# A change to a kernel

A Trainium2 kernel in Tile for eight cores. Each change is traced through the code before it is run; then its result is given, and at the end why.

## The inputs

From the reference program:

~~~python
kernel_name = 'mk_flamingo_gated_d1_seqx_r4_0b10ec'
~~~

The reference program's inputs, by name, type and shape, before any split over the cores:

~~~text
x: bfloat16 [32, 100, 512]
ctx_2048: bfloat16 [32, 361, 512]
mask_BxS2_ff1: bfloat16 [32, 361]
g_xattn: bfloat16 [1]
g_ffn: bfloat16 [1]
L0_xattn_Wq: bfloat16 [512, 512]
L0_xattn_bq: bfloat16 [512]
L0_xattn_Wk: bfloat16 [512, 512]
L0_xattn_bk: bfloat16 [512]
L0_xattn_Wv: bfloat16 [512, 512]
L0_xattn_bv: bfloat16 [512]
L0_xattn_Wqf: bfloat16 [64, 32]
L0_xattn_Wkf: bfloat16 [64, 32]
L0_xattn_Wo: bfloat16 [512, 512]
L0_xattn_bo: bfloat16 [512]
L0_ffn_w_norm: bfloat16 [512]
L0_ffn_w_gv: bfloat16 [4096, 512]
L0_ffn_w_out: bfloat16 [512, 2048]
~~~

## The kernel

This version passes the check below.

~~~python
from concourse import mybir
import concourse.bass as bass
from concourse.masks import make_identity
from concourse.kernels.custom_comms.mesh import tile_mesh_allgather_device
ALL = ("core_a", "core_b", "hbm")
ACT = mybir.ActivationFunctionType
OP = mybir.AluOpType
AX = mybir.AxisListType
ET = mybir.EngineType
GROUPS = [list(range(8))]
MAGIC = 12582912.0
def input_shard_spec():
    return {
        "x": (ALL, None, None),
        "ctx_2048": (ALL, None, None),
        "mask_BxS2_ff1": (ALL, None),
        "L0_ffn_w_gv": (ALL, None),
        "L0_ffn_w_out": (None, ALL),
    }
class Plan:
    CROSS = 0.2
    EXTRA = {"PE": 0.0, "A": 0.0, "D": 0.4, "P": 0.0}
    def __init__(self, banks):
        self.ops, self.banks = {}, banks
    def add(self, name, engs, deps, fn, banks=0, frees=(), rel=0.0, lat=0.0, bias=0.0):
        assert name not in self.ops, name
        self.ops[name] = dict(engs=engs, deps=list(deps), fn=fn, banks=banks, frees=list(frees), rel=rel, lat=lat,
                              bias=bias)
    def run(self, start):
        ops = self.ops
        users = {n: [] for n in ops}
        for n, o in ops.items():
            for d in o["deps"]:
                users[d].append(n)
        rank = {}
        def path(n):
            if n not in rank:
                o = ops[n]
                rank[n] = min(o["engs"].values()) + o["lat"] + self.CROSS + max((path(u) for u in users[n]), default=0)
            return rank[n]
        for n in ops:
            path(n)
        free, done, slots, first, log = {}, {}, [], {}, []
        waiting = dict(ops)
        while waiting:
            cand = []
            for n, o in waiting.items():
                if any(d not in done for d in o["deps"]):
                    continue
                best = None
                base = o["rel"]
                for k in range(o["banks"]):
                    i = len(slots) + k - self.banks
                    if i >= 0:
                        base = None if slots[i] is None else max(base, slots[i])
                        if base is None:
                            break
                if base is None:
                    continue
                for e, dur in o["engs"].items():
                    t = max(base, free.get(e, start))
                    for d in o["deps"]:
                        de, dt = done[d]
                        t = max(t, dt + (0 if de == e else self.CROSS) + ops[d]["lat"])
                    cost = t + dur + self.EXTRA[e]
                    if best is None or cost < best[0]:
                        best = (cost, t, e, t + dur)
                cand.append((best[1], -(rank[n] + o["bias"]), n, best[2], best[3]))
            assert cand, sorted(waiting)
            t0, e0 = min((c[0], c[3]) for c in cand)
            t, _, n, e, end = min((c for c in cand if c[3] == e0 and c[0] <= t0 + 0.1), key=lambda c: c[1])
            o = waiting.pop(n)
            done[n], free[e] = (e, end), end
            if o["banks"]:
                first[n] = len(slots)
                slots += [None] * o["banks"]
            for f, k in o["frees"]:
                slots[first[f] + k] = end
            log.append((n, e, t, end))
            o["fn"](e)
        return log
def kernel(tc, ins, outs):
    nc = tc.nc
    bf, f32 = mybir.dt.bfloat16, mybir.dt.float32
    out = outs[0]
    NB, SQ, SK = 4, 100, 361
    ST = [(0, 121), (121, 120), (241, 120)]
    row0 = [0, SK, 2 * SK, 4 * SK - 368]
    off = [b * SK - row0[b] for b in range(NB)]
    with tc.sbuf_pool(name="const", bufs=1) as cp, tc.sbuf_pool(name="work", bufs=2) as wp, tc.psum_pool(
        name="ps", bufs=8
    ) as pp, tc.manual_schedule(engines={ET.PE, ET.Activation, ET.DVE, ET.Pool, ET.SP}):
        def psum(shape, dt=f32):
            return pp.tile(shape, dt, name="ps", tag="ps")
        mm = nc.tensor.matmul
        wz = cp.tile([128, 512], bf, name="wz")
        nc.vector.memset(wz[:], 0.0)
        identf = cp.tile([128, 128], f32, name="identf")
        make_identity(nc, identf[:])
        ident = cp.tile([128, 128], bf, name="ident")
        nc.vector.tensor_copy(ident[:], identf[:])
        pw = psum([128, 512])
        for _ in range(8):
            mm(pw[:], lhsT=wz[:, 0:128], rhs=wz[:], start=True, stop=True)
        cf = ins["ctx_2048"][:, :, :].rearrange("b s d -> (b s) d")
        wkvq = cp.tile([128, 3, 4, 512], bf, name="wkvq", tag="S2")
        wkT, wvT, wqT = wkvq[:, 0], wkvq[:, 1], wkvq[:, 2]
        woT = cp.tile([128, 4, 512], bf, name="woT")
        wraw = cp.tile([128, 6, 512], bf, name="wraw")
        ctxa = cp.tile([128, NB, 4, 368], bf, name="ctxa", tag="S1")
        ctxT = [ctxa[:, b] for b in range(NB)]
        xt = cp.tile([SQ, NB, 512], bf, name="xt")
        brow = cp.tile([8, 128], bf, name="brow")
        wf4 = cp.tile([64, 2, 4, 32], bf, name="wf4")
        g2 = cp.tile([128, 2], bf, name="g2")
        mrow = cp.tile([4, SK], bf, name="mrow")
        bvb = cp.tile([128, 8, 32], bf, name="bvb")
        bo_b = cp.tile([SQ, 512], bf, name="bo_b")
        wn_b = cp.tile([SQ, 512], bf, name="wn_b")
        nc.scalar.dma_start(out=g2[:, 0:1], in_=ins["g_xattn"][None, :].to_broadcast([128, 1]))
        nc.scalar.dma_start(out=g2[:, 1:2], in_=ins["g_ffn"][None, :].to_broadcast([128, 1]))
        wkn = cp.tile([128, 4, 512], bf, name="wkn", tag="ev0")
        nc.scalar.dma_start(out=wkn[:], in_=ins["L0_xattn_Wk"][:, :].rearrange("(o p) c -> p o c", p=128))
        nc.sync.dma_start_transpose(ctxT[0], cf[row0[0] : row0[0] + 368, :])
        nc.gpsimd.dma_start(out=brow[0:4, :], in_=ins["L0_xattn_bq"][:].rearrange("(c p) -> c p", p=128))
        nc.gpsimd.dma_start(out=brow[4:8, :], in_=ins["L0_xattn_bk"][:].rearrange("(c p) -> c p", p=128))
        for i, k in enumerate(("L0_xattn_Wqf", "L0_xattn_Wkf")):
            nc.gpsimd.dma_start(out=wf4[:, i], in_=ins[k][:, None, :].to_broadcast([64, 4, 32]))
        nc.sync.dma_start_transpose(ctxT[1], cf[row0[1] : row0[1] + 368, :])
        nc.sync.dma_start_transpose(wvT, ins["L0_xattn_Wv"][:, :])
        nc.sync.dma_start(out=xt[:], in_=ins["x"][:, :, :].rearrange("b s d -> s b d"))
        nc.sync.dma_start_transpose(wraw[:, 0:4, :], ins["L0_ffn_w_gv"][:, :])
        bvv = ins["L0_xattn_bv"][:].rearrange("(g h e) -> h g e", h=2, e=32)
        for hh in range(2):
            nc.sync.dma_start(out=bvb[64 * hh : 64 * hh + 64], in_=bvv[hh : hh + 1].to_broadcast([64, 8, 32]))
        nc.sync.dma_start(out=bo_b[:], in_=ins["L0_xattn_bo"][None, :].to_broadcast([SQ, 512]))
        nc.sync.dma_start_transpose(wraw[:, 4:6, :], ins["L0_ffn_w_out"][:, :])
        nc.sync.dma_start_transpose(wqT, ins["L0_xattn_Wq"][:, :])
        nc.sync.dma_start_transpose(ctxT[2], cf[row0[2] : row0[2] + 368, :])
        nc.sync.dma_start_transpose(ctxT[3], cf[row0[3] : row0[3] + 368, :])
        nc.sync.dma_start_transpose(woT[:], ins["L0_xattn_Wo"][:, :])
        nc.sync.dma_start(out=wn_b[:], in_=ins["L0_ffn_w_norm"][None, :].to_broadcast([SQ, 512]))
        nc.gpsimd.dma_start(out=mrow[:], in_=ins["mask_BxS2_ff1"][:, :])
        onesf = cp.tile([128, 128], f32, name="onesf")
        nc.gpsimd.memset(onesf[:], 1.0)
        mhalf = cp.tile([128, 4], f32, name="mhalf")
        nc.gpsimd.memset(mhalf[:], -0.5)
        lnc = cp.tile([SQ, 2, 2], f32, name="lnc")
        for i, v in enumerate((1.0, 1.0 + 1e-5, 1e-5, 1e-10)):
            nc.gpsimd.memset(lnc[:, i // 2, i % 2 : i % 2 + 1], v)
        magic = cp.tile([128, 1], f32, name="magic")
        nc.gpsimd.memset(magic[:], MAGIC)
        bds = [cp.tile([128, 128], bf, name=f"bd{i}") for i in range(2)]
        nc.gpsimd.memset(bds[0][:], 0.0)
        nc.gpsimd.memset(bds[1][:], 0.0)
        bdq, bdk = bds
        mcol = cp.tile([128, NB, 3], f32, name="mcol")
        nc.gpsimd.memset(mcol[:], 0.0)
        bcol = cp.tile([128, 8], f32, name="bcol")
        valla = cp.tile([121, NB, 3, 16, 33], bf, name="valla", tag="S0")
        vall = [valla[:, b] for b in range(NB)]
        tg = cp.tile([128, 2], f32, name="tg")
        nc.scalar.activation(tg[:], g2[:], ACT.Tanh)
        junk = cp.tile([128, 1], f32, name="junk")
        nc.scalar.activation(junk[:], identf[:, 0:1], ACT.Silu)
        xq = cp.tile([128, 16, NB * SQ], bf, name="xq", tag="S3")
        xnT, qT, qpT = xq[:, 0:4], xq[:, 4:8], xq[:, 8:16]
        kvs_all = [cp.tile([128, 8, 33], bf, name=f"kvs{b}") for b in range(NB)]
        xb = [cp.tile([SQ, 512], f32, name=f"xb{b}") for b in range(NB)]
        x1 = xb
        hqT = [cp.tile([128, 4, 200], bf, name=f"hqT{h}") for h in range(2)]
        um = [cp.tile([128, 4, 200], f32, name=f"um{h}") for h in range(2)]
        dsc = [cp.tile([SQ, 2], f32, name=f"dsc{h}") for h in range(2)]
        ws = cp.tile([128, 2], f32, name="ws")
        wsr = cp.tile([128, 2], f32, name="wsr")
        s127 = cp.tile([128, 2], f32, name="s127")
        G = cp.tile([128, 8, 6, 512], bf, name="G")
        xa = cp.tile([SQ, NB, 512], bf, name="xa", tag="ev0")
        mv1 = cp.tile([SQ, NB, 2], f32, name="mv1")
        rs1 = cp.tile([SQ, NB], f32, name="rs1")
        asum = cp.tile([128, 2], f32, name="asum")
        tgbo = cp.tile([SQ, 512], f32, name="tgbo")
        T = {}
        def tl(key, make):
            if key not in T:
                T[key] = make()
            return T[key]
        ENG = {"A": nc.scalar, "D": nc.vector, "P": nc.gpsimd}
        plan = Plan(8)
        add = plan.add
        def ident_bias(e, o_, i_, bias):
            if e == "A":
                nc.scalar.activation(o_, i_, ACT.Identity, bias=bias)
            else:
                nc.vector.tensor_scalar(o_, i_, bias, None, op0=OP.add)
        def relu(e, o_, i_):
            if e == "A":
                nc.scalar.activation(o_, i_, ACT.Relu)
            else:
                nc.vector.tensor_scalar(o_, i_, 0.0, None, op0=OP.max)
        def copy(e, o_, i_):
            if e == "A":
                nc.scalar.activation(o_, i_, ACT.Copy)
            else:
                nc.vector.tensor_copy(o_, i_)
        R4, R3 = range(4), range(3)
        BB = 5.0
        def k_mm(b, o, cs=R4):
            ctx = ctxT[b][:, :, off[b] : off[b] + SK]
            if cs[0] == 0:
                T["Kp", b, o] = psum([128, SK])
            for c in cs:
                mm(T["Kp", b, o][:], lhsT=wkT[:, c, o * 128 : (o + 1) * 128], rhs=ctx[:, c, :], start=c == 0, stop=c == 3)
        def k_ev(b, o, e):
            kT = tl(("kT", b), lambda: wp.tile([128, 4, SK], bf, name="kT", tag="kT"))
            ident_bias(e, kT[:, o, :], T["Kp", b, o][:], bcol[:, 4 + o : 5 + o])
        def v_mm(b, j):
            s0, ns = ST[j]
            p = T["Vp", b, j] = psum([128, 512])
            for c in R4:
                mm(p[0:ns, :], lhsT=ctxT[b][:, c, off[b] + s0 : off[b] + s0 + ns], rhs=wvT[:, c, :], start=c == 0, stop=c == 3)
        def v_ev(b, j, e):
            ns = ST[j][1]
            o_ = vall[b][0:ns, j, :, 0:32]
            i_ = T["Vp", b, j][0:ns, :].rearrange("p (h e) -> p h e", e=32)
            if e == "A":
                nc.scalar.activation(o_, i_, ACT.Copy, scale=mcol[0:ns, b, j : j + 1])
            else:
                nc.vector.tensor_scalar(o_, i_, mcol[0:ns, b, j : j + 1], None, op0=OP.mult)
        def f_mm(b, j):
            s0, ns = ST[j]
            kT = T["kT", b]
            ps2 = T["Fp", b, j] = [psum([128, 4, 128]) for _ in range(2)]
            for c in R4:
                for i in range(2):
                    mm(
                        ps2[i][0:ns, c, :], lhsT=kT[64 * i : 64 * i + 64, c, s0 : s0 + ns],
                        rhs=bdk[64 * i : 64 * i + 64, :], start=True, stop=True,
                    )
        def f_ev(b, j, i, e):
            ns = ST[j][1]
            kp = tl(("kp", b, j), lambda: wp.tile([121, 4, 2, 128], bf, name="kp", tag=f"kp{j}"))
            relu(e, kp[0:ns, :, i, :], T["Fp", b, j][i][0:ns])
        def kv_mm(b):
            p = T["KVp", b] = psum([128, 8, 33])
            for g in range(8):
                for j, (s0, ns) in enumerate(ST):
                    for hh in range(2):
                        mm(
                            p[64 * hh : 64 * hh + 64, g, :],
                            lhsT=T["kp", b, j][0:ns, g // 2, g % 2, 64 * hh : 64 * hh + 64],
                            rhs=vall[b][0:ns, j, 2 * g + hh, :], start=j == 0, stop=j == 2,
                        )
        def kv_ev(b):
            p = T["KVp", b]
            tmp = wp.tile([128, 8, 32], f32, name="kvt", tag="kvt")
            nc.vector.tensor_tensor(tmp[:], p[:, :, 32:33].to_broadcast([128, 8, 32]), bvb[:], op=OP.mult)
            nc.vector.tensor_tensor(kvs_all[b][:, :, 0:32], p[:, :, 0:32], tmp[:], op=OP.add)
            nc.vector.tensor_copy(kvs_all[b][:, :, 32:33], p[:, :, 32:33])
        def s_bias():
            p = T["sp", 0] = psum([128, 8], bf)
            nc.tensor.transpose(p[:], brow[:], ident[0:8, 0:8])
        def s_feat(i):
            p = T["sp", 1 + i] = psum([128, 64], bf)
            nc.tensor.transpose(p[:], wf4[:, i].rearrange("f a d -> f (a d)"), ident[0:64, 0:64])
        def s_feat_ev(i):
            for a in R4:
                nc.vector.tensor_copy(
                    bds[i][32 * a : 32 * a + 32, 64 * (a % 2) : 64 * (a % 2) + 64],
                    T["sp", 1 + i][32 * a : 32 * a + 32, :],
                )
        def s_mask():
            p = T["sp", 3] = psum([128, 3, 4], bf)
            for j, (s0, ns) in enumerate(ST):
                nc.tensor.transpose(p[0:ns, j, :], mrow[:, s0 : s0 + ns], ident[0:4, 0:4])
        def s_mask_ev():
            for j, (s0, ns) in enumerate(ST):
                nc.vector.tensor_copy(mcol[0:ns, :, j], T["sp", 3][0:ns, j, :])
        def s_mask_col(b):
            nc.gpsimd.tensor_copy(vall[b][:, :, :, 32], mcol[0:121, b, :].unsqueeze(2).to_broadcast([121, 3, 16]))
        add("SB", {"PE": 0.1}, [], lambda e: s_bias(), banks=1, rel=14.0, bias=150)
        add("SBE", {"D": 0.1}, ["SB"], lambda e: nc.vector.tensor_copy(bcol[:], T["sp", 0][:]), frees=[("SB", 0)], bias=150)
        for i in (1, 0):
            add(f"SF{i}", {"PE": 0.08}, [], lambda e, i=i: s_feat(i), banks=1, rel=14.0, bias=140)
            add(f"SFE{i}", {"D": 0.4}, [f"SF{i}"], lambda e, i=i: s_feat_ev(i), frees=[(f"SF{i}", 0)], bias=120 + 10 * i)
        add("SM", {"PE": 0.1}, [], lambda e: s_mask(), banks=1, rel=14.0, bias=130)
        add("SME", {"D": 0.25}, ["SM"], lambda e: s_mask_ev(), frees=[("SM", 0)], bias=110)
        for b in R4:
            add(f"SMC{b}", {"P": 0.3}, ["SME"], lambda e, b=b: s_mask_col(b), bias=50)
        KREL, VREL = [13.0, 15.8, 27.2, 28.8], [17.9, 17.9, 27.2, 28.8]
        def wk_tr(c):
            p = T["wtp", c] = psum([128, 4, 128], bf)
            for o in R4:
                nc.tensor.transpose(p[:, o, :], wkn[:, o, c * 128 : (c + 1) * 128], ident[:])
        for c in R4:
            add(f"WT{c}", {"PE": 0.42}, [], lambda e, c=c: wk_tr(c), banks=1, rel=13.0, bias=160 - c)
            add(
                f"WTE{c}", {"D": 0.33}, [f"WT{c}"],
                lambda e, c=c: copy(e, wkT[:, c, :].rearrange("p (o k) -> p o k", o=4), T["wtp", c][:]),
                frees=[(f"WT{c}", 0)], bias=160 - c,
            )
        for c in R4:
            for o in R4:
                add(
                    f"K0{o}" if c == 3 else f"K0{o}c{c}", {"PE": 0.15}, [f"WTE{c}"] + ([f"K0{o}c{c-1}"] if c else []),
                    lambda e, o=o, c=c: k_mm(0, o, (c,)), banks=0 if c else 1, rel=13.4, bias=100,
                )
        for b in R4:
            hb = -BB * b
            for o in R4:
                if b > 0:
                    add(f"K{b}{o}", {"PE": 0.74}, [], lambda e, b=b, o=o: k_mm(b, o), banks=1, rel=KREL[b], bias=hb)
                add(
                    f"KE{b}{o}", {"A": 0.45, "D": 0.5}, [f"K{b}{o}", "SBE"] + ([f"F{b-2}{j}" for j in R3] if b > 1 else []),
                    lambda e, b=b, o=o: k_ev(b, o, e), frees=[(f"K0{o}c0" if b == 0 else f"K{b}{o}", 0)], bias=hb,
                )
            for j in R3:
                add(f"V{b}{j}", {"PE": 1.06}, [], lambda e, b=b, j=j: v_mm(b, j), banks=1, rel=VREL[b], bias=hb)
                add(
                    f"VE{b}{j}", {"A": 0.57, "D": 0.67}, [f"V{b}{j}", "SME"], lambda e, b=b, j=j: v_ev(b, j, e),
                    frees=[(f"V{b}{j}", 0)], bias=hb,
                )
                add(
                    f"F{b}{j}", {"PE": 0.33}, ["SFE1"] + [f"KE{b}{o}" for o in R4], lambda e, b=b, j=j: f_mm(b, j), banks=2, bias=hb
                )
                for i in range(2):
                    add(
                        f"FE{b}{j}{i}", {"A": 0.48, "D": 0.6}, [f"F{b}{j}"] + ([f"KV{b-2}"] if b > 1 else []),
                        lambda e, b=b, j=j, i=i: f_ev(b, j, i, e), frees=[(f"F{b}{j}", i)], bias=hb,
                    )
            add(
                f"KV{b}", {"PE": 0.95}, [f"SMC{b}"] + [f"FE{b}{j}{i}" for j in R3 for i in range(2)] + [f"VE{b}{j}" for j in R3],
                lambda e, b=b: kv_mm(b), banks=1, bias=hb,
            )
            add(f"KVE{b}", {"D": 0.9}, [f"KV{b}"], lambda e, b=b: kv_ev(b), frees=[(f"KV{b}", 0)], bias=hb)
        def l1_stats(b):
            st = wp.tile([128, 6], f32, name="st", tag="st")
            nc.vector.bn_stats(st[0:SQ], xt[:, b, :])
            nc.vector.bn_aggr(mv1[:, b, :], st[0:SQ])
        def l1_pow():
            ve = cp.tile([SQ, NB], f32, name="ve1")
            nc.gpsimd.tensor_scalar(ve[:], mv1[:, :, 1], 1e-5, None, op0=OP.add)
            nc.gpsimd.tensor_tensor(rs1[:], ve[:], mhalf[0:SQ, :], op=OP.pow)
        def l1_app(b):
            nc.vector.tensor_scalar(
                xa[:, b, :], xt[:, b, :], mv1[:, b, 0:1], rs1[:, b : b + 1], op0=OP.subtract, op1=OP.mult
            )
        def tr4(key, src, b):
            p = T[key, b] = psum([128, 4, SQ], bf)
            for c in R4:
                nc.tensor.transpose(p[:, c, :], src[:, c * 128 : (c + 1) * 128], ident[0:SQ, 0:SQ])
        for b in R4:
            add(f"LS{b}", {"D": 0.8}, [], lambda e, b=b: l1_stats(b), rel=19.1)
        add("LP", {"P": 1.2}, [f"LS{b}" for b in R4], lambda e: l1_pow())
        for b in R4:
            add(f"LA{b}", {"D": 0.33}, ["LP"], lambda e, b=b: l1_app(b))
            add(f"LT{b}", {"PE": 0.21}, [f"LA{b}"], lambda e, b=b: tr4("xp", xa[:, b, :], b), banks=1)
            add(
                f"LE{b}", {"A": 0.385, "D": 0.4}, [f"LT{b}"],
                lambda e, b=b: copy(e, xnT[:, :, b * SQ : (b + 1) * SQ], T["xp", b][:]), frees=[(f"LT{b}", 0)],
            )
        def q_mm(o):
            p = T["Qp", o] = psum([128, 400])
            for c in R4:
                mm(p[:], lhsT=wqT[:, c, o * 128 : (o + 1) * 128], rhs=xnT[:, c, :], start=c == 0, stop=c == 3)
        def qf_mm(o):
            ps2 = T["QFp", o] = [psum([128, 400]) for _ in range(2)]
            for i in range(2):
                mm(
                    ps2[i][:], lhsT=bdq[64 * i : 64 * i + 64, :], rhs=qT[64 * i : 64 * i + 64, o, :],
                    start=True, stop=True,
                )
        for o in R4:
            add(f"Q{o}", {"PE": 0.82}, [f"LE{b}" for b in R4], lambda e, o=o: q_mm(o), banks=1, rel=25.7)
            add(
                f"QE{o}", {"A": 0.48, "D": 0.5}, [f"Q{o}"],
                lambda e, o=o: ident_bias(e, qT[:, o, :], T["Qp", o][:], bcol[:, o : o + 1]), frees=[(f"Q{o}", 0)],
            )
            add(f"QF{o}", {"PE": 0.25}, [f"QE{o}", "SFE0"], lambda e, o=o: qf_mm(o), banks=2)
            for i in range(2):
                add(
                    f"QFE{o}{i}", {"A": 0.385, "D": 0.48}, [f"QF{o}"],
                    lambda e, o=o, i=i: relu(e, qpT[:, 2 * o + i, :], T["QFp", o][i][:]), frees=[(f"QF{o}", i)],
                )
        def w_abs():
            absj = cp.tile([128, 4, 512], bf, name="absj", tag="ev1")
            nc.scalar.activation(absj[:], wraw[:, 0:4, :], ACT.Abs, accum_out=asum[:, 0:1])
        def w_abs2():
            nc.vector.tensor_reduce(
                asum[:, 1:2], wraw[:, 4:6, :].rearrange("p c o -> p (c o)"), axis=AX.X, op=OP.add,
                apply_absolute_value=True,
            )
        def w_sum():
            p = T["wp"] = psum([128, 2])
            mm(p[:], lhsT=onesf[:], rhs=asum[:], start=True, stop=True)
        sml = cp.tile([128, 2], f32, name="sml")
        smg = cp.tile([128, 8, 2], f32, name="smg")
        def w_scale():
            ssum = cp.tile([128, 2], f32, name="ssum")
            nc.vector.tensor_reduce(ssum[:], smg[:].rearrange("p r f -> p f r"), axis=AX.X, op=OP.add)
            nc.vector.tensor_scalar(ws[:, 0:1], ssum[:, 0:1], 1.0 / (4096 * 512), 1e-5, op0=OP.mult, op1=OP.max)
            nc.vector.tensor_scalar(ws[:, 1:2], ssum[:, 1:2], 1.0 / (2048 * 512), 1e-5, op0=OP.mult, op1=OP.max)
            nc.vector.reciprocal(wsr[:], ws[:])
        def w_quant(i):
            sl = (slice(0, 4), slice(4, 6))[i]
            wa = tl("wa", lambda: cp.tile([128, 6, 512], bf, name="wa", tag="ev1"))[:, sl]
            nc.vector.tensor_scalar(wa, wraw[:, sl], wsr[:, i : i + 1], 192.0, op0=OP.mult, op1=OP.add)
            nc.vector.tensor_scalar(wa, wa, 191.0, 193.0, op0=OP.max, op1=OP.min)
            nc.vector.tensor_scalar(wraw[:, sl], wa, -192.0, None, op0=OP.add)
        def w_s127():
            nc.vector.tensor_scalar(s127[:, 0:1], ws[:, 0:1], 127.0, None, op0=OP.mult)
            nc.vector.tensor_scalar(s127[:, 1:2], ws[:, 1:2], tg[:, 1:2], 1.0 / 127.0, op0=OP.mult, op1=OP.mult)
        def w_gather():
            with tc.collective(replica_groups=GROUPS, shared_outs=[G[:]], sems=2) as cc:
                incs = []
                for i, sl in enumerate((slice(0, 4), slice(4, 6))):
                    incs.append(cc.remote_dma_broadcast_einops(
                        G[:, :, sl, :].rearrange("p r c o -> p r (c o)"),
                        wraw[:, sl].rearrange("p c o -> p (c o)"), remote_sem=cc.sems[i], repeat="R p f -> S p R f",
                    ))
                for i, sl in enumerate((slice(0, 4), slice(4, 6))):
                    cc.wait_inc(cc.sems[i], incs[i], acquire=[G[:, :, sl, :]])
        add("WA", {"A": 1.9}, [], lambda e: w_abs(), rel=21.0)
        add("WB", {"D": 1.15}, [], lambda e: w_abs2(), rel=23.7)
        add("WS", {"PE": 0.05}, ["WA", "WB"], lambda e: w_sum(), banks=1)
        add("WSE", {"D": 0.07}, ["WS"], lambda e: nc.vector.tensor_copy(sml[:], T["wp"][:]), frees=[("WS", 0)])
        add(
            "WX", {"P": 0.9}, ["WSE"],
            lambda e: tile_mesh_allgather_device(tc, smg[:], sml[:], "R p f -> S p R f", replica_groups=GROUPS),
            rel=30.7, lat=2.5,
        )
        add("WC", {"D": 0.58}, ["WX"], lambda e: w_scale(), bias=20)
        add("WQ0", {"D": 2.1}, ["WC"], lambda e: w_quant(0), bias=-20)
        add("WQ1", {"D": 1.35}, ["WC"], lambda e: w_quant(1), bias=-20)
        add("WG", {"P": 0.9}, ["WQ0", "WQ1"], lambda e: w_gather(), lat=13.0, bias=20)
        add("WGO", {"P": 0.01}, ["WG"], lambda e: None, lat=5.0)
        add("WK", {"D": 0.2}, ["WC"], lambda e: w_s127())
        def nd_mm(b):
            ps2 = T["NDp", b] = [psum([128, 8, 33]) for _ in range(2)]
            for g in range(8):
                for hh in range(2):
                    mm(
                        ps2[hh][0:SQ, g, :], lhsT=qpT[64 * hh : 64 * hh + 64, g, b * SQ : (b + 1) * SQ],
                        rhs=kvs_all[b][64 * hh : 64 * hh + 64, g, :], start=True, stop=True,
                    )
        def nd_ev(b):
            ps2 = T["NDp", b]
            dn = wp.tile([SQ, 2, 8], f32, name="dn", tag="dn")
            rc = wp.tile([SQ, 2, 8], f32, name="rc", tag="rc")
            for hh in range(2):
                nc.vector.tensor_scalar(dn[:, hh, :], ps2[hh][0:SQ, :, 32], 1e-8, None, op0=OP.add)
            nc.vector.reciprocal(rc[:], dn[:])
            att = T["att", b] = wp.tile([SQ, 8, 2, 32], bf, name="att", tag="att")
            for hh in range(2):
                nc.vector.tensor_tensor(
                    att[:, :, hh, :], ps2[hh][0:SQ, :, 0:32], rc[:, hh, :].unsqueeze(2).to_broadcast([SQ, 8, 32]),
                    op=OP.mult,
                )
        def at_ev(b, e):
            attT = T["attT", b] = wp.tile([128, 4, SQ], bf, name="attT", tag="attT")
            copy(e, attT[:], T["ap", b][:])
        def o_mm(b):
            p = T["Op", b] = psum([128, 512])
            for c in R4:
                mm(p[0:SQ, :], lhsT=T["attT", b][:, c, :], rhs=woT[:, c, :], start=c == 0, stop=c == 3)
        def o_ev(b):
            nc.vector.scalar_tensor_tensor(
                x1[b][:], T["Op", b][0:SQ, :], tg[0:SQ, 0:1], xb[b][:], op0=OP.mult, op1=OP.add
            )
            st = wp.tile([128, 6], f32, name="st", tag="st")
            mv = T["mv", b] = wp.tile([128, 2], f32, name="mv", tag="mv", bufs=4)
            nc.vector.bn_stats(st[0:SQ], x1[b][:])
            nc.vector.bn_aggr(mv[0:SQ], st[0:SQ])
            sc = T["sc", b] = wp.tile([SQ, 8], f32, name="sc", tag="sc", bufs=4)
            nc.vector.scalar_tensor_tensor(
                sc[:, 0:2], lnc[:, 0, :], mv[0:SQ, 1:2], lnc[:, 1, :], op0=OP.mult, op1=OP.add
            )
        def ln_pow(b):
            sc = T["sc", b]
            nc.gpsimd.tensor_tensor(sc[:, 2:4], sc[:, 0:2], mhalf[0:SQ, 0:2], op=OP.pow)
        def ln_y(b):
            sc = T["sc", b]
            y = T["y", b] = wp.tile([SQ, 512], f32, name="y", tag="y")
            nc.vector.scalar_tensor_tensor(
                y[:], x1[b][:], T["mv", b][0:SQ, 0:1], wn_b[:], op0=OP.subtract, op1=OP.mult
            )
            nc.vector.tensor_reduce(sc[:, 4:5], y[:], axis=AX.X, op=OP.max, apply_absolute_value=True)
        def ln_sc(b):
            sc = T["sc", b]
            nc.vector.tensor_scalar(sc[:, 5:6], sc[:, 4:5], sc[:, 3:4], 1e-5, op0=OP.mult, op1=OP.max)
            nc.vector.reciprocal(sc[:, 6:7], sc[:, 5:6])
            nc.vector.tensor_scalar(sc[:, 6:7], sc[:, 6:7], sc[:, 3:4], 127.0, op0=OP.mult, op1=OP.mult)
        def ln_q(b, e):
            y, sc = T["y", b], T["sc", b]
            if e == "A":
                nc.scalar.activation(y[:], y[:], ACT.Identity, bias=magic[0:SQ], scale=sc[:, 6:7])
            else:
                nc.vector.tensor_scalar(y[:], y[:], sc[:, 6:7], MAGIC, op0=OP.mult, op1=OP.add)
        def ln_hq(b):
            hq = T["hq", b] = wp.tile([SQ, 512], bf, name="hq", tag="hq")
            nc.vector.tensor_scalar(T["sc", b][:, 7:8], T["sc", b][:, 5:6], 1.0 / 127.0, None, op0=OP.mult)
            nc.vector.tensor_scalar(hq[:], T["y", b][:], MAGIC, T["sc", b][:, 7:8], op0=OP.subtract, op1=OP.mult)
        def res_sc(b):
            rr = T["rr", b] = wp.tile([SQ, 2], f32, name="rr", tag="rr", bufs=4)
            nc.gpsimd.tensor_tensor(rr[:, 1:2], T["sc", b][:, 2:3], tg[0:SQ, 1:2], op=OP.mult)
            nc.gpsimd.tensor_tensor(rr[:, 0:1], rr[:, 1:2], T["mv", b][0:SQ, 0:1], op=OP.mult)
            nc.gpsimd.tensor_scalar(rr[:, 0:1], rr[:, 0:1], -1.0, 0.0, op0=OP.mult, op1=OP.add)
            nc.gpsimd.tensor_scalar(rr[:, 1:2], rr[:, 1:2], 1.0, 1.0, op0=OP.add, op1=OP.mult)
        def res_ev(b, e):
            rr = T["rr", b]
            if e == "A":
                nc.scalar.activation(x1[b][:], x1[b][:], ACT.Identity, bias=rr[:, 0:1], scale=rr[:, 1:2])
            else:
                nc.vector.tensor_scalar(x1[b][:], x1[b][:], rr[:, 1:2], rr[:, 0:1], op0=OP.mult, op1=OP.add)
        add(
            "XB", {"P": 0.7}, [],
            lambda e: nc.gpsimd.tensor_scalar(tgbo[:], bo_b[:], tg[0:SQ, 0:1], 0.0, op0=OP.mult, op1=OP.add), rel=18.0,
            bias=-60,
        )
        for b in R4:
            hb = -BB * b
            add(
                f"XB{b}", {"P": 1.15}, ["XB"],
                lambda e, b=b: nc.gpsimd.tensor_tensor(xb[b][:], xt[:, b, :], tgbo[:], op=OP.add), rel=21.9, bias=-30 + hb,
            )
            add(
                f"ND{b}", {"PE": 0.45}, [f"KVE{b}"] + [f"QFE{o}{i}" for o in R4 for i in range(2)],
                lambda e, b=b: nd_mm(b), banks=2, bias=hb,
            )
            add(
                f"NDE{b}", {"D": 1.26}, [f"ND{b}"] + ([f"AT{b-2}"] if b > 1 else []), lambda e, b=b: nd_ev(b),
                frees=[(f"ND{b}", 0), (f"ND{b}", 1)], bias=hb,
            )
            add(
                f"AT{b}", {"PE": 0.21}, [f"NDE{b}"],
                lambda e, b=b: tr4("ap", T["att", b][:].rearrange("p g h e -> p (g h e)"), b), banks=1, bias=hb,
            )
            add(
                f"ATE{b}", {"A": 0.385, "D": 0.4}, [f"AT{b}"] + ([f"O{b-2}"] if b > 1 else []),
                lambda e, b=b: at_ev(b, e), frees=[(f"AT{b}", 0)], bias=hb,
            )
            add(f"O{b}", {"PE": 1.06}, [f"ATE{b}"], lambda e, b=b: o_mm(b), banks=1, rel=31.0, bias=hb)
            add(f"OE{b}", {"D": 1.75}, [f"O{b}", f"XB{b}"], lambda e, b=b: o_ev(b), frees=[(f"O{b}", 0)], bias=hb)
            add(f"LNP{b}", {"P": 0.65}, [f"OE{b}"], lambda e, b=b: ln_pow(b), bias=hb + 30)
            add(f"LNY{b}", {"D": 1.42}, [f"OE{b}"] + ([f"HQ{b-2}"] if b > 1 else []), lambda e, b=b: ln_y(b), bias=hb)
            add(f"LNS{b}", {"D": 0.52}, [f"LNP{b}", f"LNY{b}"], lambda e, b=b: ln_sc(b), bias=hb + 1)
            add(f"LNQ{b}", {"A": 0.71, "D": 0.45}, [f"LNS{b}"], lambda e, b=b: ln_q(b, e), bias=hb + 2)
            add(
                f"HQ{b}", {"D": 0.58}, [f"LNQ{b}"] + ([f"HT{b-2}"] if b > 1 else []), lambda e, b=b: ln_hq(b), bias=hb + 2
            )
            add(f"FR{b}", {"P": 0.8}, [f"LNP{b}"], lambda e, b=b: res_sc(b), bias=hb - 10)
            add(f"FRE{b}", {"A": 0.71, "D": 0.46}, [f"FR{b}", f"LNY{b}"], lambda e, b=b: res_ev(b, e), bias=hb - 10)
            add(f"HT{b}", {"PE": 0.21}, [f"HQ{b}"], lambda e, b=b: tr4("hp", T["hq", b][:], b), banks=1, bias=hb + 2)
            add(
                f"HTE{b}", {"A": 0.385, "D": 0.4}, [f"HT{b}"],
                lambda e, b=b: copy(e, hqT[b // 2][:, :, (b % 2) * SQ : (b % 2) * SQ + SQ], T["hp", b][:]),
                frees=[(f"HT{b}", 0)], bias=hb + 2,
            )
        def gv_mm(h, t2):
            ps2 = T["gp", h, t2] = [psum([128, 2, 200]), psum([128, 2, 200])]
            for ph, r0 in zip(ps2, (4, 0)):
                for i in range(2):
                    t = 2 * t2 + i
                    for c in R4:
                        mm(
                            ph[:, i, :], lhsT=G[:, r0 + t // 4, c, (t % 4) * 128 : (t % 4) * 128 + 128],
                            rhs=hqT[h][:, c, :], start=c == 0, stop=c == 3,
                        )
        def gv_silu(h, t2):
            sg = T["sg", h, t2] = wp.tile([128, 2, 200], f32, name="sg", tag="sg")
            nc.scalar.activation(sg[:], T["gp", h, t2][0][:], ACT.Silu, scale=ws[:, 0:1])
        def u_tile(h):
            return tl(("us", h), lambda: cp.tile([128, 16, 200], f32, name=f"u{h}", tag=("S1", "S0")[h]))
        def uq_tile():
            return tl("uqa", lambda: cp.tile([128, 2, 16, 200], bf, name="uqa", tag="S2"))
        def gv_mul(h, t2):
            us = u_tile(h)
            nc.vector.tensor_tensor(
                us[:, 2 * t2 : 2 * t2 + 2, :], T["gp", h, t2][1][:], T["sg", h, t2][:], op=OP.mult
            )
        UT = [(0, 4), (4, 8), (8, 12), (12, 14), (14, 16)]
        def u_max(h, q):
            us = u_tile(h)
            a0, a1 = UT[q]
            d = min(q, 3)
            nc.vector.tensor_reduce(
                um[h][:, d, :], us[:, a0:a1, :].rearrange("p t k -> p k t"), axis=AX.X, op=OP.max,
                apply_absolute_value=True,
            )
            if q > 0:
                nc.vector.tensor_tensor(um[h][:, 0, :], um[h][:, 0, :], um[h][:, d, :], op=OP.max)
        def us_a(h):
            p = T["up", h] = psum([128, 2, 128])
            for i in range(2):
                nc.tensor.transpose(p[0:SQ, i, :], um[h][:, 0, i * SQ : (i + 1) * SQ], identf[:])
        def us_b(h):
            sc = wp.tile([SQ, 3, 2], f32, name="sc2", tag="sc2")
            nc.vector.tensor_reduce(sc[:, 0, :], T["up", h][0:SQ], axis=AX.X, op=OP.max)
            nc.vector.tensor_scalar(sc[:, 1, :], sc[:, 0, :], ws[0:SQ, 0:1], 1e-5, op0=OP.mult, op1=OP.max)
            nc.vector.reciprocal(sc[:, 2, :], sc[:, 1, :])
            dg = T["dg", h] = wp.tile([SQ, 2, SQ], f32, name="dg", tag="dg")
            for i in range(2):
                nc.vector.tensor_scalar(
                    dg[:, i, :], identf[0:SQ, 0:SQ], sc[:, 2, i : i + 1], s127[0:SQ, 0:1], op0=OP.mult, op1=OP.mult
                )
            nc.vector.tensor_scalar(dsc[h][:], sc[:, 1, :], s127[0:SQ, 1:2], None, op0=OP.mult)
        def us_c(h):
            p = T["sbp", h] = psum([128, 200])
            mm(p[:], lhsT=onesf[0:SQ, :], rhs=T["dg", h][:].rearrange("p i k -> p (i k)"), start=True, stop=True)
        def us_e(h, e):
            sb = T["sb", h] = wp.tile([128, 200], f32, name="sb", tag="sb")
            copy(e, sb[:], T["sbp", h][:])
        UP = [(0, 2), (2, 4), (4, 8), (8, 12), (12, 16)]
        def u_mul(h, q, e):
            us = u_tile(h)
            t0, t1 = UP[q]
            v = us[:, t0:t1, :]
            ENG[e].tensor_tensor(v, v, T["sb", h][:].unsqueeze(1).to_broadcast([128, t1 - t0, 200]), op=OP.mult)
        def u_rnd(h, q):
            us, uq = u_tile(h), uq_tile()
            t0, t1 = UP[q]
            nc.vector.tensor_scalar(uq[:, h, t0:t1, :], us[:, t0:t1, :], MAGIC, MAGIC, op0=OP.add, op1=OP.subtract)
        def out_mm(h, i, q):
            if q == 0:
                T["fp", h, i] = psum([128, 512])
            p = T["fp", h, i]
            for t in range(*UP[q]):
                mm(
                    p[0:SQ, :], lhsT=uq_tile()[:, h, t, i * SQ : (i + 1) * SQ], rhs=G[:, t // 2, 4 + t % 2, :],
                    start=t == 0, stop=t == 15,
                )
        def x2_ev(h, i):
            b = 2 * h + i
            x2 = T["x2", b] = wp.tile([SQ, 512], bf, name="x2", tag="x2", bufs=4)
            nc.vector.scalar_tensor_tensor(
                x2[:], T["fp", h, i][0:SQ, :], dsc[h][:, i : i + 1], x1[b][:], op0=OP.mult, op1=OP.add
            )
        def send(b):
            if b < 2:
                ev = cp.tile([SQ, 8, 512], bf, name=f"ev{b}", tag=f"ev{b}")[:]
            else:
                ev = tl("evb", lambda: cp.tile([SQ, 2, 8, 512], bf, name="evb", tag="S3"))[:, b - 2]
            tile_mesh_allgather_device(tc, ev, T["x2", b][:], "R p f -> S p R f", replica_groups=GROUPS)
            nc.sync.dma_start(out=out[:, :, :].rearrange("(r b) s d -> b s r d", b=NB)[b], in_=ev)
        for h in range(2):
            hb = -30.0 * h - 20
            clear = [f"K3{o}" for o in R4] + [f"V3{j}" for j in R3] + [f"Q{o}" for o in R4]
            for t in range(8):
                add(
                    f"GV{h}{t}", {"PE": 1.65}, [f"HTE{2*h}", f"HTE{2*h+1}", "WG"], lambda e, h=h, t=t: gv_mm(h, t),
                    banks=2, bias=hb - 0.1 * t,
                )
                add(
                    f"GS{h}{t}", {"A": 0.48}, [f"GV{h}{t}"] + ([f"GM{h}{t-2}"] if t > 1 else ([] if h == 0 else [f"GM0{6+t}"])),
                    lambda e, h=h, t=t: gv_silu(h, t), frees=[(f"GV{h}{t}", 0)], bias=hb,
                )
                add(
                    f"GM{h}{t}", {"D": 0.49}, [f"GS{h}{t}"] + (clear if h == 0 else ["KV3"]),
                    lambda e, h=h, t=t: gv_mul(h, t), frees=[(f"GV{h}{t}", 1)], bias=hb,
                )
            for q in range(5):
                add(
                    f"UM{h}{q}", {"D": (1.1 if q else 0.78) if q < 3 else 0.75},
                    [f"GM{h}{t}" for t in range(UT[q][0] // 2, UT[q][1] // 2)] + ([f"UM{h}{q-1}"] if q else []),
                    lambda e, h=h, q=q: u_max(h, q), bias=hb,
                )
            add(f"UA{h}", {"PE": 0.25}, [f"UM{h}4"], lambda e, h=h: us_a(h), banks=1, bias=hb)
            add(f"UB{h}", {"D": 1.55}, [f"UA{h}", "WK"], lambda e, h=h: us_b(h), frees=[(f"UA{h}", 0)], bias=hb)
            add(f"UC{h}", {"PE": 0.41}, [f"UB{h}"], lambda e, h=h: us_c(h), banks=1, bias=hb)
            add(f"UE{h}", {"A": 0.22, "D": 0.22}, [f"UC{h}"], lambda e, h=h: us_e(h, e), frees=[(f"UC{h}", 0)], bias=hb)
            for q in range(5):
                w = (UP[q][1] - UP[q][0]) / 4
                add(f"UQ{h}{q}", {"D": 0.07 + 0.84 * w, "P": 0.07 + 1.77 * w}, [f"UE{h}"], lambda e, h=h, q=q: u_mul(h, q, e), bias=hb - 0.1 * q)
                add(f"UR{h}{q}", {"D": 0.07 + 0.43 * w}, [f"UQ{h}{q}"] + clear, lambda e, h=h, q=q: u_rnd(h, q), bias=hb - 0.1 * q)
            for i in range(2):
                b = 2 * h + i
                for q in range(5):
                    add(
                        f"OM{b}{q}", {"PE": 0.263 * (UP[q][1] - UP[q][0])}, [f"UR{h}{q}", "WGO"] + ([f"OM{b}{q-1}"] if q else []),
                        lambda e, h=h, i=i, q=q: out_mm(h, i, q), banks=0 if q else 1, bias=(0.0, -120.0, -50.0, -70.0)[b],
                    )
                add(f"X2{b}", {"D": 0.67}, [f"OM{b}4", f"FRE{b}"], lambda e, h=h, i=i: x2_ev(h, i), frees=[(f"OM{b}0", 0)], bias=hb)
                add(f"SD{b}", {"P": 0.5}, [f"X2{b}"] + (["XB0"]), lambda e, b=b: send(b), lat=7.0, bias=hb)
        plan.run(13.0)
~~~

## The check

Each version is built for the chip and then run in the instruction-level simulator with its race detector on. The run must end, and the outputs must be finite and agree with the reference within bounds. A version can fail by a data race, a semaphore race, a deadlock, NaN or inf, wrong values, a read of memory that it has not written, or a refusal by the build. The simulator fills memory that was never written with NaN and refuses most reads of bytes that still belong to an earlier tile. Tile gives a tile its slot at its first write; tiles of one tag take their slots in the order in which the code first writes them, while other ready work may be reordered; a deadlock over slots is found when the kernel is built. The race detector takes semaphore waits and drains, with what follows from them, as order. Queue order serves between TensorE's matmuls and transposes, except in the row-tile case below; on another engine it does not order a compute instruction's write after an earlier compute instruction's read, whatever the distance. It also counts as data races, when nothing orders them, two engines on one PSUM bank and 32-partition quadrant, reads included; two matmuls from different row tiles of one tiling mode into one bank and quadrant; and two Pool instructions in which different Q7 cores both read or both write the same 16 partitions, the cores being counted from each operand's start partition. A wait on an engine's compute instruction covers its earlier compute instructions. Most reads of SBUF or PSUM bytes last written under another tensor's name are refused, padding included.

## Change 1, to the kernel above

~~~diff
--- before.py
+++ after.py
@@ -1,6 +1,8 @@
 from concourse import mybir
 import concourse.bass as bass
 from concourse.masks import make_identity
+from concourse.kernels.custom_comms.operand import DstId, remote_transfer
+from concourse.libnrt import PhysicalAddress, get_dma_mask_from_physical, logical_to_physical_core_id
 from concourse.kernels.custom_comms.mesh import tile_mesh_allgather_device
 ALL = ("core_a", "core_b", "hbm")
 ACT = mybir.ActivationFunctionType
@@ -100,7 +102,7 @@
         ident = cp.tile([128, 128], bf, name="ident")
         nc.vector.tensor_copy(ident[:], identf[:])
         pw = psum([128, 512])
-        for _ in range(8):
+        for _ in range(11):
             mm(pw[:], lhsT=wz[:, 0:128], rhs=wz[:], start=True, stop=True)
         cf = ins["ctx_2048"][:, :, :].rearrange("b s d -> (b s) d")
         wkvq = cp.tile([128, 3, 4, 512], bf, name="wkvq", tag="S2")
@@ -148,8 +150,9 @@
         lnc = cp.tile([SQ, 2, 2], f32, name="lnc")
         for i, v in enumerate((1.0, 1.0 + 1e-5, 1e-5, 1e-10)):
             nc.gpsimd.memset(lnc[:, i // 2, i % 2 : i % 2 + 1], v)
-        magic = cp.tile([128, 1], f32, name="magic")
-        nc.gpsimd.memset(magic[:], MAGIC)
+        magic = cp.tile([128, 2], f32, name="magic")
+        nc.gpsimd.memset(magic[:, 0:1], MAGIC)
+        nc.gpsimd.memset(magic[:, 1:2], -MAGIC)
         bds = [cp.tile([128, 128], bf, name=f"bd{i}") for i in range(2)]
         nc.gpsimd.memset(bds[0][:], 0.0)
         nc.gpsimd.memset(bds[1][:], 0.0)
@@ -478,12 +481,13 @@
         def ln_pow(b):
             sc = T["sc", b]
             nc.gpsimd.tensor_tensor(sc[:, 2:4], sc[:, 0:2], mhalf[0:SQ, 0:2], op=OP.pow)
-        def ln_y(b):
-            sc = T["sc", b]
+        def ln_y(b, e):
             y = T["y", b] = wp.tile([SQ, 512], f32, name="y", tag="y")
-            nc.vector.scalar_tensor_tensor(
+            ENG[e].scalar_tensor_tensor(
                 y[:], x1[b][:], T["mv", b][0:SQ, 0:1], wn_b[:], op0=OP.subtract, op1=OP.mult
             )
+        def ln_max(b):
+            sc, y = T["sc", b], T["y", b]
             nc.vector.tensor_reduce(sc[:, 4:5], y[:], axis=AX.X, op=OP.max, apply_absolute_value=True)
         def ln_sc(b):
             sc = T["sc", b]
@@ -493,7 +497,7 @@
         def ln_q(b, e):
             y, sc = T["y", b], T["sc", b]
             if e == "A":
-                nc.scalar.activation(y[:], y[:], ACT.Identity, bias=magic[0:SQ], scale=sc[:, 6:7])
+                nc.scalar.activation(y[:], y[:], ACT.Identity, bias=magic[0:SQ, 0:1], scale=sc[:, 6:7])
             else:
                 nc.vector.tensor_scalar(y[:], y[:], sc[:, 6:7], MAGIC, op0=OP.mult, op1=OP.add)
         def ln_hq(b):
@@ -542,8 +546,12 @@
             add(f"O{b}", {"PE": 1.06}, [f"ATE{b}"], lambda e, b=b: o_mm(b), banks=1, rel=31.0, bias=hb)
             add(f"OE{b}", {"D": 1.75}, [f"O{b}", f"XB{b}"], lambda e, b=b: o_ev(b), frees=[(f"O{b}", 0)], bias=hb)
             add(f"LNP{b}", {"P": 0.65}, [f"OE{b}"], lambda e, b=b: ln_pow(b), bias=hb + 30)
-            add(f"LNY{b}", {"D": 1.42}, [f"OE{b}"] + ([f"HQ{b-2}"] if b > 1 else []), lambda e, b=b: ln_y(b), bias=hb)
-            add(f"LNS{b}", {"D": 0.52}, [f"LNP{b}", f"LNY{b}"], lambda e, b=b: ln_sc(b), bias=hb + 1)
+            add(
+                f"LNY{b}", {"D": 0.73}, [f"OE{b}"] + ([f"HQ{b-2}"] if b > 1 else []), lambda e, b=b: ln_y(b, e),
+                bias=hb,
+            )
+            add(f"LNM{b}", {"D": 0.68}, [f"LNY{b}"], lambda e, b=b: ln_max(b), bias=hb + 0.5)
+            add(f"LNS{b}", {"D": 0.52}, [f"LNP{b}", f"LNM{b}"], lambda e, b=b: ln_sc(b), bias=hb + 1)
             add(f"LNQ{b}", {"A": 0.71, "D": 0.45}, [f"LNS{b}"], lambda e, b=b: ln_q(b, e), bias=hb + 2)
             add(
                 f"HQ{b}", {"D": 0.58}, [f"LNQ{b}"] + ([f"HT{b-2}"] if b > 1 else []), lambda e, b=b: ln_hq(b), bias=hb + 2
@@ -616,9 +624,13 @@
             t0, t1 = UP[q]
             v = us[:, t0:t1, :]
             ENG[e].tensor_tensor(v, v, T["sb", h][:].unsqueeze(1).to_broadcast([128, t1 - t0, 200]), op=OP.mult)
-        def u_rnd(h, q):
+        def u_rnd(h, q, e):
             us, uq = u_tile(h), uq_tile()
             t0, t1 = UP[q]
+            if e == "A":
+                nc.scalar.activation(us[:, t0:t1, :], us[:, t0:t1, :], ACT.Identity, bias=magic[:, 0:1])
+                nc.scalar.activation(uq[:, h, t0:t1, :], us[:, t0:t1, :], ACT.Identity, bias=magic[:, 1:2])
+                return
             nc.vector.tensor_scalar(uq[:, h, t0:t1, :], us[:, t0:t1, :], MAGIC, MAGIC, op0=OP.add, op1=OP.subtract)
         def out_mm(h, i, q):
             if q == 0:
@@ -636,12 +648,37 @@
                 x2[:], T["fp", h, i][0:SQ, :], dsc[h][:, i : i + 1], x1[b][:], op0=OP.mult, op1=OP.add
             )
         def send(b):
-            if b < 2:
-                ev = cp.tile([SQ, 8, 512], bf, name=f"ev{b}", tag=f"ev{b}")[:]
-            else:
-                ev = tl("evb", lambda: cp.tile([SQ, 2, 8, 512], bf, name="evb", tag="S3"))[:, b - 2]
-            tile_mesh_allgather_device(tc, ev, T["x2", b][:], "R p f -> S p R f", replica_groups=GROUPS)
-            nc.sync.dma_start(out=out[:, :, :].rearrange("(r b) s d -> b s r d", b=NB)[b], in_=ev)
+            ev = cp.tile([SQ, 8, 512], bf, name=f"ev{b}", tag=f"ev{b}")
+            tile_mesh_allgather_device(tc, ev[:], T["x2", b][:], "R p f -> S p R f", replica_groups=GROUPS)
+            nc.sync.dma_start(out=out[:, :, :].rearrange("(r b) s d -> b s r d", b=NB)[b], in_=ev[:])
+        PARTS = [(2, 0, 512), (3, 0, 256), (3, 256, 512)]
+        def send_last():
+            o4 = out[:, :, :].rearrange("(r b) s d -> b s r d", b=NB)
+            dst = cp.tile([SQ, 8, 1024], bf, name="evl", tag="S3")
+            with tc.collective(replica_groups=GROUPS, shared_outs=[dst[:]], sems=3) as cc:
+                for arm in tc.SwitchCoreId([ET.Pool], n=256):
+                    node = arm.node_id_4 & 1
+                    first = arm.logical - arm.logical % 8
+                    phys = [logical_to_physical_core_id(first + r, node, trn_type="TRN2") for r in range(8)]
+                    me = arm.logical % 8
+                    pa = PhysicalAddress.from_phys(phys[0])
+                    masks = [get_dma_mask_from_physical(p, phys[0]) for p in phys]
+                    total = sum(bin(m).count("1") for m in masks)
+                    for i, (b, d0, d1) in enumerate(PARTS):
+                        sl = dst[:, :, (b - 2) * 512 + d0 : (b - 2) * 512 + d1]
+                        cc.remote_dma_fused([
+                            remote_transfer(
+                                dst_ids=[DstId(rid=pa.rid, pnc=pa.pnc)], dma_engine_mask=masks[me],
+                                remote_sem=cc.sems[i].sem, src=T["x2", b][:, d0:d1], dst=sl[:, me, :],
+                            )
+                        ])
+                    if me == 0:
+                        for i, (b, d0, d1) in enumerate(PARTS):
+                            cc.wait_inc(cc.sems[i], total, acquire=[dst[:, :, (b - 2) * 512 + d0 : (b - 2) * 512 + d1]])
+            for b, d0, d1 in PARTS:
+                nc.sync.dma_start(
+                    out=o4[b][:, :, d0:d1], in_=dst[:, :, (b - 2) * 512 + d0 : (b - 2) * 512 + d1]
+                )
         for h in range(2):
             hb = -30.0 * h - 20
             clear = [f"K3{o}" for o in R4] + [f"V3{j}" for j in R3] + [f"Q{o}" for o in R4]
@@ -671,7 +708,7 @@
             for q in range(5):
                 w = (UP[q][1] - UP[q][0]) / 4
                 add(f"UQ{h}{q}", {"D": 0.07 + 0.84 * w, "P": 0.07 + 1.77 * w}, [f"UE{h}"], lambda e, h=h, q=q: u_mul(h, q, e), bias=hb - 0.1 * q)
-                add(f"UR{h}{q}", {"D": 0.07 + 0.43 * w}, [f"UQ{h}{q}"] + clear, lambda e, h=h, q=q: u_rnd(h, q), bias=hb - 0.1 * q)
+                add(f"UR{h}{q}", {"D": 0.07 + 0.43 * w, "A": 0.5 + 1.25 * w}, [f"UQ{h}{q}"] + clear, lambda e, h=h, q=q: u_rnd(h, q, e), bias=hb - 0.1 * q)
             for i in range(2):
                 b = 2 * h + i
                 for q in range(5):
@@ -680,5 +717,7 @@
                         lambda e, h=h, i=i, q=q: out_mm(h, i, q), banks=0 if q else 1, bias=(0.0, -120.0, -50.0, -70.0)[b],
                     )
                 add(f"X2{b}", {"D": 0.67}, [f"OM{b}4", f"FRE{b}"], lambda e, h=h, i=i: x2_ev(h, i), frees=[(f"OM{b}0", 0)], bias=hb)
-                add(f"SD{b}", {"P": 0.5}, [f"X2{b}"] + (["XB0"]), lambda e, b=b: send(b), lat=7.0, bias=hb)
+                if h == 0:
+                    add(f"SD{b}", {"P": 0.5}, [f"X2{b}"], lambda e, b=b: send(b), lat=7.0, bias=hb)
         plan.run(13.0)
+        send_last()
~~~

### Trace

1. The diff, in order.
   - Imports: `DstId`, `remote_transfer`, `PhysicalAddress`, `get_dma_mask_from_physical`, `logical_to_physical_core_id`.
   - Warm-up: 8 to 11 matmuls into the bank of `pw`.
   - `magic`: [128, 1] becomes [128, 2], with a second memset of `-MAGIC`.
   - `ln_y` is split into `ln_y(b, e)` and `ln_max(b)`; `ln_q` takes `magic[0:SQ, 0:1]`.
   - Plan: `LNM{b}` sits between `LNY{b}` and `LNS{b}`.
   - `u_rnd` gains a ScalarE branch over `us` and `uq`; `UR` may take "A".
   - `send(b)` keeps tags `ev0` and `ev1`; the `evb` tile goes.
   - `send_last` is new: `dst` [100, 8, 1024] bf under tag `S3`, three semaphores, transfers to one destination, three output DMAs.
   - `SD` is added for h == 0 only and loses `XB0`; `send_last()` runs after `plan.run(13.0)`.

2. Warm-up. Each matmul has `start=True, stop=True`, a shape of 128 by 512 and one 2 KiB bank. Operand `wz` is memset in full. Three more write the same bank from the same TensorE row tile, so queue order serves. Nothing reads `pw`. Closed.

3. `magic`. Is any column read unwritten? Columns 0 and 1 are each memset over 128 partitions. `ln_q` reads column 0 on 100 partitions; `u_rnd` reads both on 128. The two memsets write disjoint bytes, and on each Q7 core the partitions are its own 16. Growth is 4 bytes a partition. Closed.

4. `ln_y` and `ln_max`. For b = 0, `LNY0` writes `T["y", 0]` on VectorE, since the plan offers only "D". `LNM0` depends on it and writes `sc[:, 4:5]`. `LNS0` waits on `LNP0` and `LNM0`, and reads columns 3 and 4.
   Could `FRE0` overwrite `x1[0]` before `ln_y` reads it? `FRE0` still lists `LNY0`, and `ln_y` holds the only `x1` read of the old pair. Could y's two slots run out? For b = 2, `LNY2` lists `HQ0`, the last reader of `y` 0, and `LNM0` lies before `HQ0` through `LNS0` and `LNQ0`. For b = 3 the same holds with `HQ1`. Tile supplies the semaphores. Closed.

5. `u_rnd` on ScalarE. The engine computes func(scale * in + bias) in fp32, as the Trainium skill's ScalarE page says. The first instruction writes us + 12582912 in fp32, a rounded integer; the second subtracts it and writes bf16 integers up to 127, exact in bf16. Shapes agree: for q = 0, [128, 2, 200] to [128, 2, 200]; q = 2 covers t 4 to 8; q = 4 covers 12 to 16.
   Does the in-place write hurt another reader? `UQ{h}{q}` precedes it, `u_max` was finished before `UA`, and `out_mm` reads `uq`, not `us`. The read after write between the two ScalarE instructions falls to Tile's tracking. Bias `magic[:, 0:1]` is a [128, 1] pointer. Closed.

6. `send` for b = 0 and 1. `ev0` was `wkn`, then `xa`; `ev1` was `absj`, then `wa`; both follow unchanged code order. `SD0` loses `XB0`, but `X20` needs `FRE0`, which needs `LNY0`, `OE0` and so `XB0`. The dependency survives by the chain. Every core receives all eight blocks through `tile_mesh_allgather_device`. Closed.

7. `send_last`, space. `dst` takes 8 × 1024 × 2 = 16384 bytes a partition; the removed `evb` took 2 × 8 × 512 × 2 = 16384 under the same tag `S3`. `xq` there took 16 × 400 × 2 = 12800. No growth.

8. `send_last`, sources. `PARTS` gives (2, 0, 512), (3, 0, 256), (3, 256, 512). `T["x2", 2]` and `T["x2", 3]` are written by `X22` and `X23` before `plan.run` returns. Tag `x2` has four slots, so all four live. Destination slices are dst columns 0:512, 512:768 and 768:1024, row `me`; source and destination are both 100 partitions by 512, 256 and 256. Sizes agree.

9. `send_last`, who receives. The destination is `DstId(rid=pa.rid, pnc=pa.pnc)` with `pa = PhysicalAddress.from_phys(phys[0])`, outside any loop over ranks.
   - Core me = 0: `sl[:, 0, :]` goes to core 0.
   - Core me = 3: `sl[:, 3, :]` goes to core 0.
   - Core me = 7: `sl[:, 7, :]` goes to core 0.
   On core 0 rows 0 to 7 are filled for each part. `total` sums the bit counts of all eight masks, each sender using `masks[me]`, so the wait on each of the three semaphores matches all eight arrivals if each mask bit posts one. How the handshake guards core 0's `S3` is inside the collective, not printed.

10. What lands in `dst` on cores 1 to 7? No transfer names them. No other line writes `dst` there: `cp.tile` allocates only, and there is no memset. The wait stands under `if me == 0:`, so those cores also wait for nothing.

11. Are the reads of `dst` confined to core 0? The loop `for b, d0, d1 in PARTS:` with `nc.sync.dma_start(` is outside the `SwitchCoreId` arms and outside the collective; it has no condition on `me`. All eight cores issue it. On core 1 the first trip reads columns 0:512 of each of 8 rows, over partitions 0 to 99.
   Byte view: row r starts at 2048 × r, so trip 0 reads 2048r to 2048r + 1023. For r = 0 to 5 these bytes lie below 12800 and were last written as `xq`. Row 7 starts at 14336, past the end of `xq`; nothing printed as `S3` writes it. Thus the read meets another tile's bytes and unwritten bytes. The old path filled `evb` on every core through the allgather.

12. Could the acquire excuse this? `acquire=[...]` is in the arm of core 0; on another core it does not run, and declaring `shared_outs=[dst[:]]` moves no bytes. Whether only core 0's output is compared is not printed, but that would affect the comparison, not this read.

13. Weighing. Arithmetic, tags and the plan hold. The unconditional output DMA of `dst` on cores 1 to 7 is certain on every schedule, ahead of any output comparison. The forecast is a refused read of bytes that hold `xq` data or were never written. The remaining doubt is whether the run holds those seven cores to the same rule.

Verdict before the run: it reads memory that it has not written, or goes out of bounds (chance of passing: 24 in 100).

### Result

The version read memory that it had not written, or went out of bounds.

~~~text
concourse.bass_interp.WorkerFailure: Worker process crashed during simulation: 2 (exit code 1), 3 (exit code 1), 4 (exit code 1), 5 (exit code 1), 6 (exit code 1), 7 (exit code 1)
Worker 2 raised RuntimeError: Attempt to read data for sbuf tensor evl_1702 (id: 158) accessed memory that's potentially conflicting with
- xq_185 (line 169, id: 33)
(The other workers' errors are in this exception's `raised`, and on stderr.)
~~~

## Trying a fix

Steps 9 to 11 found it: worker 2's `evl_1702` (id 158) is `dst`, and `xq_185` (line 169, id 33) is the earlier `S3` tile. Workers 2 to 7 are listed, others not. The fix lets delivery reach every core that stores the result; a guarded store would leave peers' outputs incomplete.

~~~diff
--- before.py
+++ after.py
@@ -657,23 +657,12 @@
             dst = cp.tile([SQ, 8, 1024], bf, name="evl", tag="S3")
             with tc.collective(replica_groups=GROUPS, shared_outs=[dst[:]], sems=3) as cc:
-                for arm in tc.SwitchCoreId([ET.Pool], n=256):
-                    node = arm.node_id_4 & 1
-                    first = arm.logical - arm.logical % 8
-                    phys = [logical_to_physical_core_id(first + r, node, trn_type="TRN2") for r in range(8)]
-                    me = arm.logical % 8
-                    pa = PhysicalAddress.from_phys(phys[0])
-                    masks = [get_dma_mask_from_physical(p, phys[0]) for p in phys]
-                    total = sum(bin(m).count("1") for m in masks)
-                    for i, (b, d0, d1) in enumerate(PARTS):
-                        sl = dst[:, :, (b - 2) * 512 + d0 : (b - 2) * 512 + d1]
-                        cc.remote_dma_fused([
-                            remote_transfer(
-                                dst_ids=[DstId(rid=pa.rid, pnc=pa.pnc)], dma_engine_mask=masks[me],
-                                remote_sem=cc.sems[i].sem, src=T["x2", b][:, d0:d1], dst=sl[:, me, :],
-                            )
-                        ])
-                    if me == 0:
-                        for i, (b, d0, d1) in enumerate(PARTS):
-                            cc.wait_inc(cc.sems[i], total, acquire=[dst[:, :, (b - 2) * 512 + d0 : (b - 2) * 512 + d1]])
+                incs = []
+                for i, (b, d0, d1) in enumerate(PARTS):
+                    incs.append(cc.remote_dma_broadcast_einops(
+                        dst[:, :, (b - 2) * 512 + d0 : (b - 2) * 512 + d1],
+                        T["x2", b][:, d0:d1], remote_sem=cc.sems[i], repeat="R p f -> S p R f",
+                    ))
+                for i, (b, d0, d1) in enumerate(PARTS):
+                    cc.wait_inc(cc.sems[i], incs[i], acquire=[dst[:, :, (b - 2) * 512 + d0 : (b - 2) * 512 + d1]])
             for b, d0, d1 in PARTS:
                 nc.sync.dma_start(
~~~

Each core now receives eight rows of every part, and each store depends on its own acquired count. The broadcast form matches the passing `w_gather`, while the three parts, single collective and late stores remain. The tile size is unchanged. New risks are the broadcast's handling of partial columns on 100 partitions and a hidden fault in the new ScalarE rounding. Both look small, since shapes, slots and dependencies agree. Chance of passing: 87 in 100.

The patched version passed the check.

The run confirms that the stores pass once every core receives all three parts; the patched version was not run on a chip. The patch cures the fault. It gives up the transfers to core 0 alone and sends each part to all eight cores, while the tile, the split into parts and the single collective stay. The run does not show whether the outputs of cores 1 to 7 are compared, nor does it test any other hunk alone.

## Why change 1 failed

A slot's new tile holds nothing of its own until something writes it under its name, and the check refuses most reads of bytes last written under another tile's. Before the change, `tile_mesh_allgather_device` filled `evb` on every core ahead of that core's store. The change kept a store on every core and left only core 0 with a writer.

On a chip nothing refuses such a read: those cores would copy whatever the slot held, old `xq` bytes among it, into their own `out`. Whether that harms depends on whose output is used, which the printed lines do not say.

The trace in hindsight. The forecast was right, and steps 9 to 11 decided it. The doubt in step 13, whether those seven cores are held to the same rule, is settled for worker 2, whose error is printed; workers 3 to 7 crashed too, their errors not shown, and worker 8 is not in the list. The doubt of step 12, whether only core 0's output is compared, stays open, since the patched version delivers the data to every core. Step 10 says that, because the wait stands under `if me == 0:`, "those cores also wait for nothing". That is false: the wait executes nothing by itself, and a reader after the join waits for the largest total over the arms, the join padding the others. Step 12's "on another core it does not run" is true only in that `acquire=` runs as an instruction on no core. It does not follow that it has no effect there, since after the join it orders the later readers on every core; it moves no bytes on any. The finding rests on neither point.

To carry over. When a gather to every core becomes a send to one core, check that each later read of the destination on the other cores still has a writer under that tile's name, above all where the slot held an earlier tile.
